# A change to a kernel

A Trainium2 kernel in raw Bass. Each change is traced through the code before it is run; then its result is given, and at the end why.

## The inputs

From the reference program:

~~~python
kernel_name = 'mk_cond_resid_d1_seqx_r2_4b7b71'
_drawn_inputs = setup_inputs
def setup_inputs(seed: int=0):
    np.random.seed(seed)
    _w = jnp.asarray
    def _rec_inputs():
        import jax
        import jax.numpy as jnp
        _rk = jax.random.key(seed)
        x = -0.000125 + 0.9999 * jax.random.normal(jax.random.fold_in(_rk, 1), (16, 512, 512), jnp.float32)
        _lenS = 512 - jax.random.randint(jax.random.fold_in(_rk, 7), (16,), 0, max(1, 512 // 4) + 1, jnp.int32)
        _lenS2 = 512 - jax.random.randint(jax.random.fold_in(_rk, 8), (16,), 0, max(1, 512 // 4) + 1, jnp.int32)
        itok_B_0_7 = jax.random.randint(jax.random.fold_in(_rk, 11), (16,), 0, 8, jnp.int32)
        return (x, itok_B_0_7)
    x, itok_B_0_7 = _rec_inputs()
    def _L0_cond_setup():
        import jax, jax.numpy as jnp
        import numpy as np
        IN, HID, OUT, PART, E = (512, 2048, 512, 128, 8)
        B, N = (16, 1024)
        key = jax.random.key(seed)
        ks = jax.random.split(key, 8)
        s1 = 1.0 / np.sqrt(IN)
        s2 = 1.0 / np.sqrt(HID)
        return {'x': jax.random.normal(ks[0], (B, N, IN), dtype=jnp.float32), 'indices': jax.random.randint(ks[1], (B,), 0, E, dtype=jnp.int64), 'W1': jax.random.uniform(ks[2], (IN, HID), jnp.float32, -s1, s1), 'b1': jax.random.uniform(ks[3], (HID,), jnp.float32, -s1, s1), 'W2': jax.random.uniform(ks[4], (HID, OUT - PART), jnp.float32, -s2, s2), 'b2': jax.random.uniform(ks[5], (OUT - PART,), jnp.float32, -s2, s2), 'We': jax.random.uniform(ks[6], (E, HID, PART), jnp.float32, -s2, s2), 'be': jax.random.uniform(ks[7], (E, PART), jnp.float32, -s2, s2)}
    _L0_cond_all = _L0_cond_setup()
    _L0_cond_in = {k: v for k, v in _L0_cond_all.items() if k in ('W1', 'b1', 'W2', 'b2', 'We', 'be')}
    del _L0_cond_all
    return {'x': x, 'itok_B_0_7': itok_B_0_7, 'L0_cond_W1': _L0_cond_in['W1'], 'L0_cond_b1': _L0_cond_in['b1'], 'L0_cond_W2': _L0_cond_in['W2'], 'L0_cond_b2': _L0_cond_in['b2'], 'L0_cond_We': _L0_cond_in['We'], 'L0_cond_be': _L0_cond_in['be']}
def setup_inputs(seed=0):
    import zlib
    import numpy as np
    out = dict(_drawn_inputs(seed))
    spreads = {}
    factors = {'L0_cond_b1': 6.363, 'L0_cond_b2': 4.872, 'L0_cond_be': 8.0}
    for name, (base, spread) in spreads.items():
        noise = np.random.default_rng([zlib.crc32(name.encode()), seed]).standard_normal(out[name].shape)
        drawn = base * np.exp(spread * noise) if base else spread * noise
        out[name] = jnp.asarray(drawn.astype(out[name].dtype))
    for name, factor in factors.items():
        out[name] = (out[name] * factor).astype(out[name].dtype)
    return out
~~~

## The kernel

This version passes the check below. Parts that the changes do not touch are left out, as marked.

~~~python
from contextlib import ExitStack
import concourse.bass as bass
from concourse import mybir
P = 128
B, N, IN, HID, OUT = 16, 512, 512, 2048, 512
PART, E = 128, 8
SHARED = OUT - PART
NH = N // 2
KC = IN // P
KH = KC // 2
HT = HID // P
OT = OUT // P
ST = SHARED // P
D = 4
C = HT // D
# ... lines 16 to 18 left out
PLAIN = 2
# ... lines 20 to 56 left out
def build(nc, x, idx, w1, w1f, w2, w2p, w2o, we, b1, b2, be, out):
    with ExitStack() as ctx:
        def sb(name, shape, dt):
            return ctx.enter_context(nc.sbuf_tensor(name, shape, dt))
        def sem(name):
            return ctx.enter_context(nc.semaphore(name))
# ... lines 63 to 69 left out
        w2_sums = sb("w2_sums", [P, 2, D, 4, 2, P], F16)
# ... lines 71 to 88 left out
        all_e_max = sb("all_e_max", [P, E], BF16)
# ... lines 90 to 102 left out
        e_scale = sb("e_scale", [P, 1], F32)
        out_inv = sb("out_inv", [P, 2], F32)
        scale = sb("scale", [P, 2, 2], F32)
        inv = sb("inv", [P, 2, 2], F32)
        undo1 = sb("undo1", [P, 2, D], F32)
        undo2 = sb("undo2", [P, 2, 2], F32)
        banks = ctx.enter_context(nc.psum_tensor("banks", [P, 2, 2, NH], F32))
        out_ps = ctx.enter_context(nc.psum_tensor("out_ps", [P, 2, N], F32))
        q_ps = ctx.enter_context(nc.psum_tensor("q_ps", [P, 4, 2, NH], F32))
        tops = q_ps[:, 3, 1]
        w1_tops, w2_tops, first_x_tops = tops[:, 0:D], tops[:, D:2 * D], tops[:, 2 * D:2 * D + KC]
        x_tops, e_tops, all_e_tops = tops[:, 12:14], tops[:, 14:15], tops[:, 16:16 + E]
        xy = out_ps[:, 1].rearrange("p (j n) -> p j n", j=2)
        late_x_tops = xy[:, 0, 0:2]
        heads = out_ps[:, 0].rearrange("p (j n) -> p j n", j=2)
        x_loaded = [sem("x_loaded_even"), sem("x_loaded_odd")]
        first_x_loaded = [sem(f"first_x_loaded{k}") for k in range(2)]
        w1_loaded = [sem(f"w1_loaded{d}") for d in range(D)]
        w1_rest_loaded = sem("w1_rest_loaded")
        w1_reloaded = sem("w1_reloaded")
        w2_reloaded = sem("w2_reloaded")
        w2_loaded = [sem(f"w2_loaded{d}") for d in range(D)]
# ... lines 125 to 131 stand in the diff
        ones_set = sem("ones_set")
        first_x_max_done = sem("first_x_max_done")
        first_x_all_done = sem("first_x_all_done")
        x_max_read = sem("x_max_read")
        x_max_done = sem("x_max_done")
        x_all_done = sem("x_all_done")
        w1_max_done = sem("w1_max_done")
        w1_all_done = sem("w1_all_done")
        w2_max_done = sem("w2_max_done")
        w2_all_done = sem("w2_all_done")
        e_max_done = sem("e_max_done")
        e_all_done = sem("e_all_done")
        all_e_max_done = sem("all_e_max_done")
        all_e_all_done = sem("all_e_all_done")
        all_e_step = sem("all_e_step")
        all_e_scaled = sem("all_e_scaled")
        first_step = sem("first_step")
        first_h_scaled = sem("first_h_scaled")
        x_step = sem("x_step")
        e_step = sem("e_step")
        x_scaled = sem("x_scaled")
        w1_scaled = sem("w1_scaled")
        w2_scaled = sem("w2_scaled")
        e_scaled = sem("e_scaled")
# ... lines 156 to 210 left out
        out_ready = [sem(f"out_ready{o}") for o in range(OT)]
        def place(r, part):
            return h_ring[:, r, part].rearrange("p a n -> p (a n)").bitcast(F32)
        def w1_raw(d):
            if d == 2:
                return x_raw[:, 1].rearrange("p k n -> p (k n)")
            if d == 3:
                return t_sum[:, :, :, :].rearrange("p a k n -> p (a k n)")
            return place(d, 1)
        s_sum = place(1, 1)
        w2_s_sum = t_sum[:, :, :, :].rearrange("p a k n -> p (a k n)").rearrange("p (g k n) -> p g k n", g=2, k=4)
        def w2_raw(d):
            if d < 2:
                raw = w2_sums[:, :, :, :, :, :].rearrange("p a d k j c -> p (a d k j c)").bitcast(F32)
                return raw[:, d * C * SHARED:(d + 1) * C * SHARED]
            return place(0, 1)[:, :C * SHARED] if d == 3 else kept[:, :, :, :].rearrange("p k j n -> p (k j n)")
        eh_raw = t_sum[:, :, :, :].rearrange("p a k n -> p (a k n)").rearrange("p (g k n) -> p g k n", g=2, k=4)
        es = e_raw[:, :, :].rearrange("p d n -> p (d n)").bitcast(F16).rearrange("p (a d n) -> p a d n", a=2, d=D)
        kept_xy = h_ring[:, :, :, :, :].rearrange("p r s a n -> p (r s a n)").bitcast(F32).rearrange(
            "p (q n) -> p q n", q=8)[:, :, 3 * NH:]
        KEPT_A, KEPT_B, KEPT_57 = slice(0, 2), slice(4, 6), slice(1, 5, 3)
        def s4_place(t, d, n):
# ... lines 233 to 238 stand in the diff
            if i in T_OF:
                return t_sum[:, T_OF[i]]
            return {P1: x_block(par, 0, 0), P2: x_block(par, 1, 0), P3: x_block(par, 1, 1)}[i]
        first_x = [t[:, :, :, :].rearrange("p i k n -> p (i k n)")[:, :KC * N].rearrange("p (k n) -> p k n", k=KC)
                   for t in (x_hi, x_lo)]
        def first_bank(n):
            if n % RING == 3:
                return out_ps[:, 0]
            bank = banks[:, n % RING] if n % RING < 2 else q_ps[:, 2]
            return bank.rearrange("p j n -> p (j n)")
        def flat(t, d, a, n):
            return t[:, d, a:a + n].rearrange("p a k j c -> p (a k j c)")
        def u_block(d, i, n):
            return u[:, d % 2, AT[i, n]]
        def u_flat(d):
            return u[:, d % 2].rearrange("p a j n -> p (a j n)")
        def u_tile(t, c):
            i, j = c // 2, c % 2
            a, z = AT[i, 0], AT[i, 1]
            return t[:, a:z + 1:z - a, j]
        def full(b):
            return not isinstance(b, int) or b >= FULL
        def first_full(b):
            return isinstance(b, int) and b == FULL
        def half_number(b, half):
            return 2 * (b - FULL) + half
        def plain(b):
            return isinstance(b, int) and b < PLAIN
        def group_free(engine, b, d):
            if d < D - 1:
                engine.wait_ge(l2_done, (D - 1) * b + d + 1)
            elif plain(b):
                engine.wait_ge(plain_summed, OT * b + OT)
            else:
                engine.wait_ge(q_summed, 4 * (b - PLAIN) + 4)
        def u_free(engine, b, d):
            if isinstance(b, int) and D * b + d - 2 < D * PLAIN:
                engine.wait_ge(h_lo_done, D * b + d - 1)
            else:
                engine.wait_ge(ht_lo_done, D * (b - PLAIN) + d - 1)
        def h_free(engine, b, d):
            if d >= 2:
                group_free(engine, b, d - 2)
            elif not (isinstance(b, int) and b == 0):
# ... lines 283 to 287 left out
        def _(sp):
# ... lines 289 to 295 left out
            def load_expert(b, par, after=None):
                e = sp.value_load(idx[0:1, bass.ds(b, 1)], min_val=0, max_val=E - 1)
                if after is not None:
                    sp.wait_ge(e_lo_done, after)
                sp.dma_start(e_raw[:, :, :].rearrange("p d n -> p (d n)"),
                             we[bass.ds(e, 1)].rearrange("a p n -> (a p) n")).then_inc(e_loaded, 16)
                sp.dma_start(be_sb[:, par:par + 1],
                             be[bass.ds(e, 1)].rearrange("a p n -> (a p) n")).then_inc(e_loaded, 16)
            def load_half(b, half, par=None):
                e = sp.value_load(idx[0:1, bass.ds(b, 1)], min_val=0, max_val=E - 1)
                if par is not None:
                    e_next = sp.value_load(idx[0:1, bass.ds(b + 1, 1)], min_val=0, max_val=E - 1)
# ... lines 308 to 314 left out
                sp.dma_start(eh_raw[:, :, 0:2].rearrange("p g k n -> p g (k n)"),
                             we[bass.ds(e, 1), :, v].rearrange("a p (g n) -> (a p) g n", g=2)).then_inc(eh_loaded, 16)
                if par is not None:
# ... lines 318 to 328 left out
            def reload_w1(d):
                if d > 0:
                    sp.wait_ge(s_lo_done, d)
                sp.dma_start(s_sum, w1[d]).then_inc(w1_reloaded, 16)
# ... lines 333 to 348 left out
                sp.dma_start(x_raw[:, 0, KH * k:KH * (k + 1)], x[0, :, KH * k:KH * (k + 1)]
                             ).then_inc(first_x_loaded[k], 16)
                sp.dma_start(w1_raw(0)[:, half * k:half * (k + 1)], w1f[:, half * k:half * (k + 1)]
                             ).then_inc(w1_rest_loaded if k else w1_loaded[0], 16)
            load_w1(1)
            sp.dma_start(b1_sb[:, :], b1).then_inc(b1_loaded, 16)
            load_w1(2)
            load_w1(3)
            load_w2(0)
            load_w2(1)
            load_w2(2)
            sp.wait_ge(w1_max_done, D)
            sp.wait_ge(first_l1_done, C)
            load_w2(3)
            load_expert(0, 0)
            sp.dma_start(b2_sb[:, :], b2).then_inc(b2_loaded, 16)
            sp.wait_ge(w1_lo_done, 3)
            for k in range(KC):
                load_x(1, 1, k)
            reload_w1(0)
            reload_w1(1)
            load_expert(1, 1, D)
            reload_w1(2)
# ... lines 372 to 380 stand in the diff
            load_expert(2, 0, 2 * D)
            reload_w2(0)
            reload_w2(1)
            store(1, 1, 0)
            store(1, 1, 1)
            reload_x(3, 1, 0)
            store(1, 1, 2)
            reload_x(3, 1, 1)
            store(1, 1, 3)
            reload_x(3, 1, 2)
            reload_x(3, 1, 3)
            e = sp.value_load(idx[0:1, FULL:FULL + 1], min_val=0, max_val=E - 1)
            sp.wait_ge(residual_done, FULL - 1)
            load_bias(e, 1)
            full_batch(3, 1)
            full_batch(4, 0)
            with sp.Fori(0, B // 2 - 3) as pair:
                full_batch(2 * pair + 5, 1)
                full_batch(2 * pair + 6, 0)
            full_batch(B - 1, 1, True)
            sp.wait_ge(q_mixed, 6 * (B - 1 - PLAIN) + 1)
            sp.dma_start(out[B - 1, 0, :, :NH], x_raw[:, 1, 0, :NH]).then_inc(out_stored[0], 16)
            for o in (1, 2, 3):
                store(B - 1, 1, o)
            sp.wait_ge(out_ready[0], B)
            sp.dma_start(out[B - 1, 0, :, NH:], x_raw[:, 1, 0, NH:]).then_inc(out_stored[0], 16)
            for o in range(OT):
                sp.wait_ge(out_stored[o], 16 * B if o > 0 else 16 * B + 16)
        @block.gpsimd
# ... lines 410 to 418 stand in the diff
                act.wait_ge(x_scaled, 1)
                nc.scalar.activation(first_x[0][:, k], x_raw[:, 0, k], ACT.Copy,
                                     scale=scale[:, 0, 0:1]).then_inc(first_x_hi, 1)
            def x_split(b, par, i):
                if i in T_OF:
                    act.wait_ge(t_added, 4 * (b - 1) + T_READY[i])
                if isinstance(b, int) and b == 1:
                    act.wait_ge(first_l1_done, HT)
                else:
                    act.wait_ge(l1_done, OPS * (strassen(b, 0) - 1) + i + 1)
                act.wait_ge(x_scaled, b + 1)
                nc.scalar.activation(x_hi[:, i], x_operand(par, i), ACT.Copy,
                                     scale=scale[:, par, 0:1]).then_inc(x_hi_done, 1)
            def w1_split(d, a=0, n=4):
                act.wait_ge(w1_scaled, d if d > 0 else D)
                if d == 0:
                    act.wait_ge(w1_reloaded, 16)
                raw = w1_raw(d) if d > 0 else s_sum
                nc.scalar.activation(flat(w1_hi, d, a, n), raw[:, a * BLOCK:(a + n) * BLOCK], ACT.Copy,
                                     scale=w1_scale[:, d:d + 1]).then_inc(w1_hi_done, 1)
            def s_split(d):
                act.wait_ge(s_added, 4 * d + 4)
                act.wait_ge(first_l1_done, C * d + C)
                nc.scalar.activation(flat(w1_hi, d, 3, 4), s_sum, ACT.Copy,
                                     scale=w1_scale[:, d:d + 1]).then_inc(s_hi_done, 1)
            def h_split(b, par, d):
                if isinstance(b, int) and b == 0:
                    act.wait_ge(first_h_scaled, 1)
                    act.wait_ge(first_gelu_done, C * d + C)
                else:
                    act.wait_ge(gelu_done, strassen(b, d) + 1)
                h_free(act, b, d)
                n = 3 * N if full(b) else C * N
                nc.scalar.activation(h_ring[:, d % 2, 0, 0, :n], u_flat(d)[:, :n], ACT.Copy,
                                     scale=scale[:, par, 1:2]).then_inc(h_hi_done, 1)
            def ht_split(b, par, d):
                if plain(b):
# ... lines 456 to 469 stand in the diff
            def q_keep(b, par):
                if plain(b):
                    return
                act.wait_ge(q_summed, 4 * (b - PLAIN) + 1)
                if not (isinstance(b, int) and b == PLAIN):
                    act.wait_ge(out_ready[1], b)
                nc.scalar.activation(u_mix[:, :], q_ps[:, 0, 0], ACT.Copy, scale=undo2[:, par, 0:1]).then_inc(q_kept, 1)
            def w2_split(d):
                act.wait_ge(w2_scaled, 1)
                nc.scalar.activation(w2_hi[:, d].rearrange("p c n -> p (c n)"), w2_raw(d), ACT.Copy,
                                     scale=w2_scale[:, :]).then_inc(w2_hi_done, 1)
            def e_split(b, d):
                act.wait_ge(e_scaled, b + 1)
                if not (isinstance(b, int) and b == 0):
                    if d < D - 1 or plain(b - 1):
                        group_free(act, b - 1, d)
                    else:
                        act.wait_ge(o_summed, 2 * (b - 1 - PLAIN) + 2)
                nc.scalar.activation(e_hi[:, d].rearrange("p c n -> p (c n)"), e_raw[:, d], ACT.Copy,
                                     scale=e_scale[:, :]).then_inc(e_hi_done, 1)
            def eh_split(b, half):
                act.wait_ge(eh_loaded, 32 * half_number(b, half) + 32)
                if first_full(b):
                    act.wait_ge(all_e_scaled, 1)
# ... lines 494 to 497 left out
            def s1_split(half):
                act.wait_ge(es_added, 4 * half + 1)
                for g in range(2):
                    done = nc.scalar.activation(s1_place(w2_hi, 2 * half + g, 1)[:, 0],
                                                eh_raw[:, g, 3].rearrange("p (j n) -> p j n", j=2), ACT.Copy,
                                                scale=w2_scale[:, :])
                done.then_inc(s1_hi_done, 1)
            def es_split(b, half):
                n = half_number(b, half)
                act.wait_ge(es_added, 4 * n + 3)
                if first_full(b) and half == 0:
# ... lines 509 to 518 left out
            def xy_keep(b, par, late):
                k = b - FULL
                act.wait_ge(xy_summed, 4 * k + (2 if late else 1))
                if not first_full(b):
# ... lines 523 to 526 left out
            def residual(b, par):
                if isinstance(b, int) and b == 0:
# ... lines 529 to 532 left out
                if full(b):
# ... lines 534 to 540 left out
            def keep(b, d, k):
                s = strassen(b, d)
                first = isinstance(b, int) and s == 0
# ... lines 544 to 556 left out
            def gelus(b, par, d):
                s = strassen(b, d)
                un = undo1[:, par, d:d + 1]
                act.wait_ge(c22_added, s + 1)
                for j in range(2):
                    t = u_block(d, 1, 1)[:, j]
                    nc.scalar.activation(t, t, ACT.Gelu, scale=un, bias=b1_sb[:, C * d + 2 + j:C * d + 3 + j])
                act.wait_ge(l1_done, OPS * s + P4 + 1)
                u_free(act, b, d)
                for j in range(2):
                    done = nc.scalar.activation(u_block(d, 1, 0)[:, j], banks[:, BANK_A, j], ACT.Gelu, scale=un,
                                                bias=b1_sb[:, C * d + 2 + j:C * d + 3 + j])
                done.then_inc(c21_read, 1)
            def last_gelus(b, par, d):
                s = strassen(b, d)
                un = undo1[:, par, d:d + 1]
                act.wait_ge(c12_added, s + 1)
                for j in range(2):
                    t = u_tile(u[:, d % 2], j)
                    done = nc.scalar.activation(t, t, ACT.Gelu, scale=un,
                                                bias=b1_sb[:, C * d + j:C * d + j + 1])
                done.then_inc(gelu_done, 1)
            def full_batch(b, par, last=False):
                for i in (P4,) if first_full(b) else (P5, P7, P4):
                    x_split(b, par, i)
                keep(b, 0, 0)
                h_split(b - 1, 1 - par, 3)
                x_split(b, par, P3)
                keep(b, 0, 1)
# ... lines 586 to 596 stand in the diff
                keep(b, 1, 1)
                residual(b, par)
                keep(b, 1, 2)
                ht_split(b, par, 0)
                gelus(b, par, 1)
                last_gelus(b, par, 1)
                keep(b, 2, 0)
                h_split(b, par, 1)
                eh_split(b, 1)
# ... lines 606 to 615 stand in the diff
                es_split(b, 1)
                keep(b, 3, 1)
                xy_keep(b, par, True)
                keep(b, 3, 2)
                ht_split(b, par, 2)
                gelus(b, par, 3)
                if not last:
                    x_split(b + 1, 1 - par, P1)
                    x_split(b + 1, 1 - par, P2)
                last_gelus(b, par, 3)
                if not last:
                    x_split(b + 1, 1 - par, P6)
            def batch(b, par, last=False, sums=False, w2_s=False):
                keep(b, 0, 0)
                h_split(b - 1, 1 - par, 3)
                if isinstance(b, int) and b == 1:
                    w2_split(3)
                    e_split(0, 3)
                keep(b, 0, 1)
                ht_split(b - 1, 1 - par, 3)
                keep(b, 0, 2)
                if sums:
                    s_split(1)
                if w2_s:
                    w2_s_split(0)
                gelus(b, par, 0)
                last_gelus(b, par, 0)
# ... lines 643 to 652 left out
                if w2_s:
                    w2_s_split(1)
                gelus(b, par, 1)
                last_gelus(b, par, 1)
# ... lines 657 to 666 left out
                gelus(b, par, 2)
                last_gelus(b, par, 2)
# ... lines 669 to 678 left out
                gelus(b, par, 3)
# ... lines 680 to 682 left out
                last_gelus(b, par, 3)
                if isinstance(b, int) and b == 1:
# ... lines 685 to 724 left out
            batch(2, 0, w2_s=True)
# ... lines 726 to 735 left out
        def _(dve):
            def top(to, of):
                return nc.vector.tensor_reduce(to, of, AX.X, ALU.max, apply_absolute_value=True)
# ... lines 739 to 748 left out
            def first_x_top(k):
                dve.wait_ge(first_x_loaded[k // KH], 16)
                top(first_x_max[:, k:k + 1], x_raw[:, 0, k]).then_inc(first_x_max_done, 1)
# ... lines 752 to 754 left out
            def x_top(b, par, loads):
                dve.wait_ge(x_loaded[par], 64 * loads)
                top(x_max[:, 0:1], x_raw[:, par].rearrange("p k n -> p (k n)")).then_inc(x_max_read, 1)
                dve.wait_ge(x_max_read, b)
                h_top(b)
            def e_top(b):
                dve.wait_ge(e_loaded, 32 * (b + 1))
                top(e_max[:, :], e_raw[:, :, :].rearrange("p d n -> p (d n)")).then_inc(e_max_done, 1)
            def w1_top(d):
# ... lines 764 to 766 left out
                top(w_max[:, d:d + 1], w1_raw(d)).then_inc(w1_max_done, 1)
            def w2_top(d):
                dve.wait_ge(w2_loaded[d], 16)
                top(w_max[:, D + d:D + d + 1], w2_raw(d)).then_inc(w2_max_done, 1)
            def x_scales(b, par):
                base = 2 * b - 2
                dve.wait_ge(x_all_done, b + 1)
                of = late_x_tops if full(b - 1) else x_tops
                nc.vector.tensor_scalar(exps[:, :], of.bitcast(I32), EXP_MASK, None, ALU.bitwise_and
                                        ).then_inc(x_step, 1)
                dve.wait_ge(x_step, base + 1)
                nc.vector.tensor_scalar(inv[:, par].bitcast(I32), exps[:, :], EXP_MIN, -float(TOP_SUMS << 23),
                                        ALU.max, ALU.add).then_inc(x_step, 1)
                dve.wait_ge(x_step, base + 2)
                nc.vector.tensor_scalar(scale[:, par].bitcast(I32), inv[:, par].bitcast(I32), -1.0, float(254 << 23),
                                        ALU.mult, ALU.add)
                if full(b):
                    nc.vector.tensor_scalar(undo2[:, par], out_inv[:, :], inv[:, par, 1:2], None, ALU.mult)
                nc.vector.tensor_scalar(undo1[:, par], w1_inv[:, :], inv[:, par, 0:1], None, ALU.mult
                                        ).then_inc(x_scaled, 1)
            def e_scales(b, par):
                dve.wait_ge(e_all_done, b + 1)
                power(e_tops, e_exps[:, :], out_inv[:, 1:2], e_scale[:, :], TOP, e_step, 2 * b)
                nc.vector.tensor_scalar(undo2[:, par], out_inv[:, :], inv[:, par, 1:2], None, ALU.mult
# ... lines 791 to 798 stand in the diff
                dve.wait_ge(all_e_step, 1)
                nc.vector.tensor_tensor(all_e_top[:, :], all_e_top[:, :], w2_top_all[:, :], ALU.max
                                        ).then_inc(all_e_step, 1)
                dve.wait_ge(all_e_step, 2)
                dve.wait_ge(e_scaled, FULL)
                power(all_e_top[:, :], e_exps[:, :], out_inv[:, 1:2], all_e_scale[:, :], TOP_SUMS, all_e_step, 2
                      ).then_inc(all_e_scaled, 1)
            def first_x_scale():
                dve.wait_ge(first_x_all_done, 1)
                nc.vector.tensor_reduce(first_top[:, :], first_x_tops, AX.X, ALU.max).then_inc(first_step, 1)
                dve.wait_ge(first_step, 1)
                power(first_top[:, :], exps[:, 0:1], inv[:, 0, 0:1], scale[:, 0, 0:1], TOP_SUMS, first_step, 1
                      ).then_inc(x_scaled, 1)
            def w1_scales(d, base):
                dve.wait_ge(w1_all_done, 1 if d == 1 else D)
                power(w1_tops[:, d:d + 1], w_exps[:, :], w1_inv[:, d:d + 1], w1_scale[:, d:d + 1], TOP_SUMS,
                      first_step, base)
                nc.vector.tensor_scalar(undo1[:, 0, d:d + 1], w1_inv[:, d:d + 1], inv[:, 0, 0:1], None, ALU.mult
                                        ).then_inc(w1_scaled, 1)
            def first_h_top():
                base = 5
                dve.wait_ge(w1_max_done, D)
                nc.vector.tensor_reduce(w1_top_all[:, :], w_max[:, :D], AX.X, ALU.max).then_inc(first_step, 1)
# ... lines 822 to 824 left out
                top(h_base[:, :], b1_sb[:, :])
# ... lines 826 to 844 left out
            def add_t(b, par):
                b11, b12, b21, b22 = (x_block(par, k, n) for k in (0, 1) for n in (0, 1))
                base = 4 * (b - 1)
                if isinstance(b, int) and b == 1:
                    dve.wait_ge(w1_lo_done, D)
                elif isinstance(b, int) and b == PLAIN:
                    dve.wait_ge(x_lo_done, OPS * (b - 1))
                elif isinstance(b, int) and b == PLAIN + 1:
# ... lines 853 to 864 left out
            def w1_split(d, a=0, n=4):
                dve.wait_ge(w1_hi_done, a // 2 + 1 if d == 1 else d + 1 if d > 0 else D + 1)
                raw = w1_raw(d) if d > 0 else s_sum
                split_lo(flat(w1_lo, d, a, n), raw[:, a * BLOCK:(a + n) * BLOCK], w1_scale[:, d:d + 1],
# ... lines 869 to 894 left out
            def h_split(b, d, par):
                dve.wait_ge(h_hi_done, D * b + d + 1)
                n = 3 * N if full(b) else C * N
                split_lo(h_ring[:, d % 2, 0, 1, :n], u_flat(d)[:, :n], scale[:, par, 1:2],
                         h_ring[:, d % 2, 0, 0, :n]).then_inc(h_lo_done, 1)
            def add_ht(b, d):
# ... lines 901 to 903 left out
                base = 4 * (D * (b - PLAIN) + d)
# ... lines 905 to 912 left out
            def ht_split(b, d, par):
                if plain(b):
                    return
                dve.wait_ge(ht_hi_done, D * (b - PLAIN) + d + 1)
# ... lines 917 to 923 left out
            def add_es(b, half):
# ... lines 925 to 930 left out
                if first_full(b):
# ... lines 932 to 965 left out
            def w2_s_split(half):
                dve.wait_ge(w2_s_hi_done, half + 1)
                hi, lo = (w2_sums[:, a, 2 * half:2 * half + 2].rearrange("p d k j c -> p (d k j c)") for a in (0, 1))
# ... lines 969 to 987 left out
            def finish(b, par, o):
                if plain(b):
                    dve.wait_ge(plain_summed, OT * b + o + 1)
                else:
                    dve.wait_ge(o_summed, 2 * (b - PLAIN) + o - 1)
# ... lines 993 to 997 left out
            def mix(b, par, bank):
# ... lines 999 to 1002 left out
                k = b - PLAIN
# ... lines 1004 to 1014 left out
                elif bank == 1:
# ... lines 1016 to 1020 left out
                elif bank == 2:
# ... lines 1022 to 1032 left out
            def mix_c12(b, par):
                if plain(b):
                    return
                k = b - PLAIN
# ... lines 1037 to 1078 left out
            def take_p3(b, par):
                k, c12 = b - FULL, r_tiles(par)[1]
                dve.wait_ge(q_summed, 4 * (b - PLAIN) + 4)
# ... lines 1082 to 1084 left out
            def full_batch(b, par, loads=None):
                sure = full(b - 1)
                for i in (P4,) if first_full(b) else (P5, P7, P4):
# ... lines 1088 to 1137 left out
                if loads is not None:
                    x_top(b + 1, 1 - par, loads)
# ... lines 1140 to 1142 left out
                if loads is not None:
                    x_scales(b + 1, 1 - par)
                ht_split(b, 2, par)
                if loads is not None:
                    x_split(b + 1, 1 - par, P1)
                c12(b, 3)
                if loads is not None:
                    x_split(b + 1, 1 - par, P2)
                    add_t(b + 1, 1 - par)
                    x_split(b + 1, 1 - par, P6)
            def batch(b, par, loads=None, sums=False, w2_s=False):
                c11(b, 0)
                h_split(b - 1, 3, 1 - par)
                if isinstance(b, int) and b == 1:
                    w2_split(3)
                    e_split(0, 3)
                add_ht(b - 1, 3)
                if w2_s:
                    all_e_tops_of(6)
                if not sums:
                    e_top(b)
                if sums:
                    add_s(1)
                if w2_s:
                    add_w2_s(0)
                c22(b, 0)
                ht_split(b - 1, 3, 1 - par)
                if sums:
# ... lines 1171 to 1186 stand in the diff
                e_split(b, 1)
                if sums:
                    add_s(2)
                if w2_s:
                    add_w2_s(1)
                c22(b, 1)
                ht_split(b, 0, par)
                mix(b - 1, 1 - par, 1)
                if sums:
                    s_split(2)
                if w2_s:
                    w2_s_split(1)
# ... lines 1199 to 1204 stand in the diff
                finish(b - 1, 1 - par, 3)
                c11(b, 2)
                mix(b - 1, 1 - par, 3)
                h_split(b, 1, par)
                add_ht(b, 1)
                e_split(b, 2)
                e_split(b, 3)
                if sums:
                    add_s(3)
                c22(b, 2)
                if sums:
                    all_e_tops_of(2)
                ht_split(b, 1, par)
# ... lines 1218 to 1227 stand in the diff
                    x_scales(b + 1, 1 - par)
                add_ht(b, 2)
                if loads is not None:
                    add_t(b + 1, 1 - par)
                c22(b, 3)
                ht_split(b, 2, par)
                if sums:
                    all_e_tops_of(4)
                if loads is not None:
                    x_split(b + 1, 1 - par, P1)
                    x_split(b + 1, 1 - par, P2)
                c12(b, 3)
                if loads is not None:
                    for i in (P6, P5, P7):
                        x_split(b + 1, 1 - par, i)
                if isinstance(b, int) and b == 1:
                    x_split(b + 1, 1 - par, P4)
                    x_split(b + 1, 1 - par, P3)
                    all_e_tops_of(5)
            nc.vector.memset(ones[:, :], 1.0).then_inc(ones_set, 1)
            for k in range(KC):
                first_x_top(k)
            first_x_scale()
# ... lines 1251 to 1279 left out
            x_top(1, 1, 1)
# ... lines 1281 to 1293 left out
            batch(2, 0, 2, w2_s=True)
# ... lines 1295 to 1317 left out
        def _(pe):
# ... lines 1319 to 1322 left out
            def first_group():
                raw = w1_raw(0).rearrange("p (k c m) -> p k c m", k=KC, c=C)
                for k in range(KC):
# ... lines 1326 to 1328 left out
                    for c in range(C):
                        last = nc.tensor.matmul(first_bank(c), raw[:, k, c], x_raw[:, 0, k],
# ... lines 1331 to 1333 left out
                        if k == 0 and c == 2:
                            pe.wait_ge(first_x_max_done, KC)
                            total(first_x_tops, first_x_max[:, :]).then_inc(first_x_all_done, 1)
                        if k == KH and c == 0:
                            w1_total(1)
            def first_layer1(d, c):
# ... lines 1340 to 1342 left out
                elif c == 0:
# ... lines 1344 to 1352 left out
            def layer1(b, d, i):
                s = strassen(b, d)
                begun = not (isinstance(b, int) and s == 0)
                if isinstance(b, int) and b == 1:
# ... lines 1357 to 1383 left out
            def plain_unit(b, d, o, c):
# ... lines 1385 to 1387 left out
                if first and not (isinstance(b, int) and b == 0):
                    pe.wait_ge(out_ready[o], b)
                elif first and o == 2:
# ... lines 1391 to 1401 left out
            def product_unit(b, d, i):
                bank, n = Q_PLACE[i]
                if d == 0 and n == 0:
                    if not (isinstance(b, int) and b == PLAIN):
                        if bank < 3:
                            pe.wait_ge(q_taken, 3 * (b - 1 - PLAIN) + bank + 1)
                        elif not full(b):
                            pe.wait_ge(out_ready[0], b)
                    elif bank < 2:
                        pe.wait_ge(out_ready[bank], b)
                if d == 0 and i == P1 and not (isinstance(b, int) and b == PLAIN):
                    pe.wait_ge(q_kept, b - PLAIN)
                part = 0 if i in (P1, P2, P3) else 1
                k, t = H_BLOCK[i]
                for j in range(2):
# ... lines 1417 to 1419 left out
                    else:
                        hi, lo = (w2_sums[:, a, d, W2_SUM[i], j] for a in (0, 1))
                    at = (2 * AT[k, t] + j) * NH
                    opens = d == 0 and j == 0 and i in Q_OPENS and not (full(b) and i == P3)
# ... lines 1424 to 1428 left out
            def mixed_unit(b, d, i):
                k, begun = b - FULL, not first_full(b)
                half, opens = 0, False
                if i in HALF_A:
# ... lines 1433 to 1439 left out
                    elif opens:
                        pe.wait_ge(xy_kept, 2 * k + 2)
                        if not (isinstance(b, int) and b == B - 1):
                            pe.wait_ge(x_scaled, b + 2)
                elif i in HALF_B:
# ... lines 1445 to 1451 left out
                elif i == P3:
# ... lines 1453 to 1470 left out
                if i == P5 and d % 2 == 0 and first_full(b):
                    pe.wait_ge(s1_lo_done, d // 2 + 1)
                part = 0 if i in (P1, P2, P3) else 1
                for j in range(2):
                    if i in (P1, P2):
                        hi, lo = (t[:, d, (0 if i == P1 else 2) + j] for t in (e_hi, e_lo))
                    elif i == P3:
                        hi, lo = (s4_place(t, d, 1)[:, 0, j] for t in (w2_hi, w2_lo))
                    elif i == P5:
                        hi, lo = (s1_place(t, d, 1)[:, 0, j] for t in (w2_hi, w2_lo))
                    elif i == P4:
# ... lines 1482 to 1491 left out
                elif i in (P5, P6) and d % 2 == 1:
                    done.then_inc(xy_summed, 1)
                elif i == P2 and d == D - 1:
                    done.then_inc(r_summed, 1)
                return done
            def full_unit(b, d, unit, units):
# ... lines 1498 to 1502 left out
                if unit == of_t[0]:
                    pe.wait_ge(ht_lo_done, D * (b - PLAIN) + d + 1)
                done = mixed_unit(b, d - back, i) if pair else product_unit(b, d, i)
                if unit == len(units) - 1 and d < D - 1:
                    done.then_inc(l2_done, 1)
            def layer2(b, d, unit):
                if full(b):
                    return full_unit(b, d, unit, ODD if d % 2 else EVEN)
                if plain(b):
                    if unit == 0:
                        pe.wait_ge(h_lo_done, D * b + d + 1)
                        if b == 0:
                            pe.wait_ge(w2_lo_done, d + 1)
                    done, end = plain_unit(b, d, unit // C, unit % C), OT * C - 1
                else:
                    end = sum(Q_UNITS) - 1
                    if unit == 0:
                        pe.wait_ge(h_lo_done, D * b + d + 1)
                    if unit == 2:
                        pe.wait_ge(ht_lo_done, D * (b - PLAIN) + d + 1)
                        if isinstance(b, int) and b == PLAIN:
                            pe.wait_ge(w2_s_lo_done, d // 2 + 1)
                    if unit < 6:
                        done = product_unit(b, d, (P1, P2, P6, P5, P7, P4)[unit])
                    elif unit < end:
                        done = plain_unit(b, d, 2 + (unit - 6) // C, (unit - 6) % C)
# ... lines 1529 to 1534 stand in the diff
                if unit == end and d < D - 1:
                    done.then_inc(l2_done, 1)
            def total(to, of, start=True):
                return nc.tensor.matmul(to, ones[:, :P], of, start=start, stop=True, skip_group_check=True)
            def w1_total(d):
                pe.wait_ge(w1_max_done, 1 if d == 1 else D)
                total(w1_tops[:, d:d + 1], w_max[:, d:d + 1]).then_inc(w1_all_done, 1)
            def x_total(b):
                pe.wait_ge(x_max_done, b + 1)
                if full(b - 1):
                    pe.wait_ge(xy_kept, 2 * (b - 1 - FULL) + 2)
                    total(late_x_tops, x_max[:, :]).then_inc(x_all_done, 1)
                else:
                    total(x_tops, x_max[:, :], b <= PLAIN).then_inc(x_all_done, 1)
            def e_total(b):
                pe.wait_ge(e_max_done, b + 1)
                total(e_tops, e_max[:, :], isinstance(b, int) and b <= PLAIN).then_inc(e_all_done, 1)
            def step(b, d, last=False):
                b2, d2 = (b, d - LAG) if d >= LAG else (b - 1, d - LAG + D)
                unit = 0
                for i in range(OPS):
                    layer1(b, d, i)
                    if d == D - 1 and i == (P7 if full(b) else P6) and not last:
                        x_total(b + 1)
                    for _ in range((UNITS if plain(b2) else FULL_UNITS[d2 % 2] if full(b2) else Q_UNITS)[i]):
                        layer2(b2, d2, unit)
# ... lines 1561 to 1569 stand in the diff
                    first_layer1(1, c)
                    if c == 1:
                        x_total(0)
                        for d in (2, 3, 0):
                            w1_total(d)
                for c in range(C):
                    first_layer1(2, c)
                for c in range(C):
                    first_layer1(3, c)
                    if c == 0:
                        pe.wait_ge(w2_max_done, D)
                        total(w2_tops, w_max[:, D:2 * D]).then_inc(w2_all_done, 1)
                    if c == 2:
                        e_total(0)
                for unit in range(OT * C):
                    layer2(0, 0, unit)
                x_total(1)
                for unit in range(OT * C):
                    layer2(0, 1, unit)
            pe.wait_ge(ones_set, 1)
            for _ in range(WARM):
                nc.tensor.matmul(out_ps[:, 1, :N // 2], ones[:, :P], ones[:, :], start=True, stop=True)
            first_batch()
# ... lines 1593 to 1604 left out
def kernel(x, itok_B_0_7, L0_cond_W1, L0_cond_b1, L0_cond_W2, L0_cond_b2, L0_cond_We, L0_cond_be):
# ... lines 1606 to 1621 left out
    arrays = {
# ... lines 1623 to 1628 left out
        "w2o": by_group(np.asarray(L0_cond_W2)[:, 2 * P:]).reshape(2, 2, P, C * P).transpose(0, 2, 1, 3).reshape(2, P, HID // 2),
        "we": by_group(L0_cond_We).transpose(0, 2, 1, 3, 4, 5).reshape(E, P, HID),
        "b1": by_group(np.asarray(L0_cond_b1).reshape(HID, 1)).transpose(1, 0, 2, 3, 4).reshape(P, HT),
        "b2": np.asarray(L0_cond_b2).reshape(ST, P).T,
        "be": np.asarray(L0_cond_be).reshape(E, P, 1),
# ... lines 1634 to 1642 left out
~~~

## The check

Each version is built for the chip and then run in the instruction-level simulator with its race detector on. The run must end, and the outputs must be finite and agree with the reference within bounds. A version can fail by a data race, a semaphore race, a deadlock, NaN or inf, wrong values, a read of memory that it has not written, or a refusal by the build. The simulator fills memory that was never written with NaN and refuses most reads of bytes that still belong to an earlier tile. The race detector takes semaphore waits and drains, with what follows from them, as order. Queue order serves between TensorE's matmuls and transposes, except in the row-tile case below; on another engine it does not order a compute instruction's write after an earlier compute instruction's read, whatever the distance. It also counts as data races, when nothing orders them, two engines on one PSUM bank and 32-partition quadrant, reads included; two matmuls from different row tiles of one tiling mode into one bank and quadrant; and two Pool instructions in which different Q7 cores both read or both write the same 16 partitions, the cores being counted from each operand's start partition. A wait on an engine's compute instruction covers its earlier compute instructions. Most reads of SBUF or PSUM bytes last written under another tensor's name are refused, padding included.

## Change 1, to the kernel above

~~~diff
--- before.py
+++ after.py
@@ -125,7 +125,7 @@
         e_loaded = sem("e_loaded")
         b1_loaded = sem("b1_loaded")
         b2_loaded = sem("b2_loaded")
-        all_e_loaded = sem("all_e_loaded")
+        all_e_loaded = [sem("all_e_loaded_even"), sem("all_e_loaded_odd")]
         eh_loaded = sem("eh_loaded")
         be_loaded = sem("be_loaded")
         out_stored = [sem(f"out_stored{o}") for o in range(OT)]
@@ -233,6 +233,9 @@
             return t[:, d:d + n, 0:2, P:2 * P]
         def s1_place(t, d, n):
             return t[:, d:d + n, 0:2, 2 * P:3 * P]
+        def all_e_raw(e):
+            raw = w2_sums[:, :, :, :, :, :].rearrange("p a d k j c -> p (a d k j c)").bitcast(F32)
+            return raw[:, (e % 2) * HID:(e % 2 + 1) * HID]
         def x_block(par, kh, nh):
             return x_raw[:, par, KH * kh:KH * (kh + 1), NH * nh:NH * (nh + 1)]
         def x_operand(par, i):
@@ -372,9 +375,9 @@
             store(0, 0, 0)
             store(0, 0, 1)
             reload_x(2, 0, 0)
+            reload_w1(3)
             store(0, 0, 2)
             reload_x(2, 0, 1)
-            reload_w1(3)
             store(0, 0, 3)
             reload_x(2, 0, 2)
             reload_x(2, 0, 3)
@@ -410,9 +413,9 @@
         def _(pool):
             pool.wait_ge(w2_lo_done, D)
             for e in range(E):
-                if e > 0:
-                    pool.wait_ge(all_e_max_done, e)
-                nc.gpsimd.dma_start(place(0, 1), we[e]).then_inc(all_e_loaded, 16)
+                if e > 1:
+                    pool.wait_ge(all_e_max_done, e - 1)
+                nc.gpsimd.dma_start(all_e_raw(e), we[e]).then_inc(all_e_loaded[e % 2], 16)
         @block.scalar
         def _(act):
             def first_x_split(k):
@@ -456,14 +459,13 @@
                     return
                 act.wait_ge(ht_added, 4 * (D * (b - PLAIN) + d) + 4)
                 if d % 2 == 0:
-                    if isinstance(b, int) and b == PLAIN and d == 0:
-                        act.wait_ge(all_e_max_done, E)
-                    elif full(b) and not (first_full(b) and d == 0):
+                    if full(b) and not (first_full(b) and d == 0):
                         act.wait_ge(t_freed, 2 * (b - FULL) + d // 2)
                 nc.scalar.activation(h_ring[:, d % 2, 1, 0], u_flat(d), ACT.Copy,
                                      scale=scale[:, par, 1:2]).then_inc(ht_hi_done, 1)
             def w2_s_split(half):
                 act.wait_ge(w2_s_added, 4 * half + 4)
+                act.wait_ge(all_e_max_done, E)
                 nc.scalar.activation(w2_sums[:, 0, 2 * half:2 * half + 2].rearrange("p d k j c -> p (d k j c)"),
                                      w2_s_sum.rearrange("p g k n -> p (g k n)"), ACT.Copy, scale=w2_scale[:, :]
                                      ).then_inc(w2_s_hi_done, 1)
@@ -586,11 +588,11 @@
                 keep(b, 0, 2)
                 eh_split(b, 0)
                 ht_split(b - 1, 1 - par, 3)
-                if first_full(b):
-                    s1_split(0)
                 gelus(b, par, 0)
                 last_gelus(b, par, 0)
                 keep(b, 1, 0)
+                if first_full(b):
+                    s1_split(0)
                 h_split(b, par, 0)
                 es_split(b, 0)
                 q_keep(b - 1, 1 - par)
@@ -606,10 +608,10 @@
                 keep(b, 2, 1)
                 ht_split(b, par, 1)
                 keep(b, 2, 2)
+                gelus(b, par, 2)
+                last_gelus(b, par, 2)
                 if first_full(b):
                     s1_split(1)
-                gelus(b, par, 2)
-                last_gelus(b, par, 2)
                 keep(b, 3, 0)
                 h_split(b, par, 2)
                 xy_keep(b, par, False)
@@ -791,8 +793,8 @@
                                         ).then_inc(e_scaled, 1)
             def all_e_tops_of(*experts):
                 for e in experts:
-                    dve.wait_ge(all_e_loaded, 16 * e + 16)
-                    top(all_e_max[:, e:e + 1], place(0, 1)).then_inc(all_e_max_done, 1)
+                    dve.wait_ge(all_e_loaded[e % 2], 16 * (e // 2) + 16)
+                    top(all_e_max[:, e:e + 1], all_e_raw(e)).then_inc(all_e_max_done, 1)
             def all_e_scales():
                 dve.wait_ge(all_e_all_done, 1)
                 nc.vector.tensor_reduce(all_e_top[:, :], all_e_tops, AX.X, ALU.max).then_inc(all_e_step, 1)
@@ -1171,16 +1173,14 @@
                     s_split(1)
                     e_top(b)
                 if w2_s:
+                    all_e_tops_of(7)
                     w2_s_split(0)
-                    all_e_tops_of(7)
                 c12(b, 0)
                 if sums:
                     all_e_tops_of(0)
                 c11(b, 1)
                 h_split(b, 0, par)
                 e_scales(b, par)
-                if w2_s:
-                    all_e_scales()
                 add_ht(b, 0)
                 mix(b - 1, 1 - par, 0)
                 e_split(b, 0)
@@ -1199,6 +1199,8 @@
                 c12(b, 1)
                 if sums:
                     all_e_tops_of(1)
+                if w2_s:
+                    all_e_scales()
                 mix(b - 1, 1 - par, 2)
                 mix_c12(b - 1, 1 - par)
                 finish(b - 1, 1 - par, 2)
@@ -1218,10 +1220,10 @@
                 if sums:
                     s_split(3)
                 c12(b, 2)
+                if loads is not None:
+                    x_top(b + 1, 1 - par, loads)
                 if sums:
                     all_e_tops_of(3)
-                if loads is not None:
-                    x_top(b + 1, 1 - par, loads)
                 c11(b, 3)
                 h_split(b, 2, par)
                 if loads is not None:
@@ -1529,6 +1531,7 @@
                     else:
                         if d == 0:
                             pe.wait_ge(e_scaled, b + 1)
+                            pe.wait_ge(all_e_scaled, 1)
                         elif d == 1:
                             pe.wait_ge(x_scaled, b + 2)
                         done = product_unit(b, d, P3)
@@ -1561,9 +1564,10 @@
                         unit += 1
                 if d == 0 and not full(b):
                     e_total(b)
-                    if b == PLAIN:
-                        pe.wait_ge(all_e_max_done, E)
-                        total(all_e_tops, all_e_max[:, :]).then_inc(all_e_all_done, 1)
+                if d == 1 and isinstance(b, int) and b == PLAIN:
+                    pe.wait_ge(all_e_max_done, E)
+                    pe.wait_ge(e_scaled, b + 1)
+                    total(all_e_tops, all_e_max[:, :]).then_inc(all_e_all_done, 1)
             def first_batch():
                 first_group()
                 for c in range(C):
~~~

### Trace

1. The hunks, in order:
   - `all_e_loaded` becomes two semaphores, by parity.
   - `all_e_raw(e)` is added: two 2048-element F32 buffers inside `w2_sums`.
   - SP: `reload_w1(3)` moves before `store(0,0,2)`.
   - Pool: DMAs go to `all_e_raw(e)` and wait for `all_e_max_done >= e - 1`.
   - ACT: `ht_split` loses its `all_e_max_done` wait and `w2_s_split` gains one. `s1_split(0)` and `s1_split(1)` move later.
   - DVE: `all_e_tops_of` reads the new place. Expert 7 moves before `w2_s_split(0)`, `all_e_scales()` moves after `c12(b,1)`, and `x_top` moves before expert 3.
   - PE: P3 of the half-plain batch gains `all_e_scaled`. The all-expert total moves from d=0 to d=1 and waits for `e_scaled`.

2. Size and name. `w2_sums` is 2·4·4·2·128 F16 = 8192 elements = 16384 bytes, or 4096 F32. The slices are 0:2048 and 2048:4096, which fits exactly. DMA writer and DVE reader both use the tensor `w2_sums`, so no foreign name is read.

3. Do the loads destroy `w2_raw(0)` and `w2_raw(1)`, F32 0:1536 and 1536:3072 of the same tensor? Pool first does `pool.wait_ge(w2_lo_done, D)`. The lo split for d=3 is in batch 1 and follows the ACT split in `w2_split`. The raw loads themselves were awaited in `w2_top`. All earlier accesses are ordered.

4. Buffer reuse by trips. e=0 and e=1 go out together, to disjoint halves and separate semaphores. e=2 waits for count 1, the top of expert 0. e=4 waits for 3, the top of expert 2. e=7 waits for 6, the top of expert 5. Experts are topped in order 0 to 7, so count e-1 always means that expert e-2 was read.

5. Can two DMAs fill one semaphore? The top of e waits for `16 * (e // 2) + 16`: 16, 16, 32, 32, up to 64, 64. The DMA of e+2 is issued only after the top of e, which waited for the full count. The Trainium skill's DMA page warns of two in-flight DMAs on one semaphore; here one per semaphore is in flight.

6. `w2_s_split` overwrites the expert buffers. The ACT hi write is `w2_sums[:, 0, ...]`, the even buffer. It now waits for `all_e_max_done` 8, covering experts 6 and 7. The DVE lo write lands in a=1, the odd buffer, after `w2_s_hi_done`, hence also after top 7. Queue order alone would not serve for this write after read, but the chain through ACT does.

7. Does that ACT wait deadlock? DVE in batch 2 runs c11, h_split, top 6, e_top(2), add_w2_s(0), c22(2,0), then top 7, and only then `w2_s_split(0)`. ACT has already issued keeps 0 to 2 and h_split(1,3) when it waits. The old DVE order, with 7 after the split, would have locked; the new one does not.

8. The removed wait in `ht_split(2,0)` protected `place(0, 1)` from expert reads. Its remaining earlier tenants are `w1_raw(0)`, whose readers SP waited for before `load_w2(3)`, and `w2_raw(3)`. ACT and DVE read it in batch 1, and ACT now waits for `ht_added` 4, a later DVE increment that covers the DVE reads. The DVE lo write follows `ht_hi_done`. Nothing printed still loads experts there.

9. The moved PE total writes bank `q_ps[:, 3]`. DVE reads `e_tops` in that bank in `e_scales(2)`. `pe.wait_ge(e_scaled, b + 1)` is 3, incremented by the `undo2` instruction after that read. That closes the bank conflict before the total.

10. Does `start=True` in step(2,1) break an open group? The printed calls `layer2(0,0)` and `layer2(0,1)` before the steps fit LAG = 2, so step(2,1) carries layer2(1,3), a plain batch. The `out_ready[bank]` waits for banks 0 and 1 in `product_unit` suggest that plain outputs do not use bank 3, though `plain_unit`'s placing is left out. Batch 2's products begin in step(2,2).

11. DVE then reads `all_e_tops` in bank 3. Which PE write follows? P3 at d=0; its existing `e_scaled` and `x_scaled` waits fit it being the product beside the tops. The new `pe.wait_ge(all_e_scaled, 1)` precedes it. P3 opens with start, clearing bits, so x_total(3) without start in step(2,3) overwrites as before.

12. Circular wait? PE at the end of step(2,1) needs top 7 and e_scales(2). e_scales needs e_total(2), issued at the end of step(2,0), and c11(2,1), fed by layer 1 already issued. `all_e_scales` comes after c12(2,1), fed by the same step, and needs only that total. P3 in step(2,2) is later. No cycle appears.

13. `all_e_scales` rewrites `e_exps` and `out_inv[:, 1:2]`. `dve.wait_ge(e_scaled, FULL)` covers the earlier reads. x_scales(3) reads `out_inv` after `x_all_done` 4, incremented by PE after it waited for `all_e_scaled`. The same-engine read after write is thus ordered by semaphores.

14. SP: `reload_w1(3)` waits for `s_lo_done` 3, from DVE s_split(2), before `finish(0,2)` in batch 1. It depends on no store of o=2, so the move cannot lock. x_top(2) waits for `reload_x(2,0,3)`, behind `store(0,0,3)`; finish(0,3) precedes c11(1,2), hence x_top. `all_e_tops_of(3)` behind it only delays Pool.

15. ACT `s1_split(0)` now follows both gelus of (3,0). If the DVE lo split waited for `s1_hi_done` before c22(3,0) or c12(3,0), this would lock. Those DVE lines are left out. It still precedes `es_split(b, 0)`, and `s1_split(1)` still precedes `es_split(b, 1)`, so guards built on the later ACT splits still cover its reads. The printed PE wait on `s1_lo_done` is in layer 2, which lags layer 1 by two groups. No printed cycle exists.

16. The destinations of `reload_w2` are also left out, so an overlap with the expert buffers cannot be shown.

17. Weighing: no printed line yields a fault. The riskiest new access is the expert loads and tops inside `w2_sums`, closed by `act.wait_ge(all_e_max_done, E)` and the Pool waits. The second is the bank 3 read of `all_e_tops`, closed by `pe.wait_ge(all_e_scaled, 1)`. The residual risk is a deadlock around the moved `s1_split`. The forecast is a pass.

Verdict before the run: it passes the check (chance of passing: 80 in 100).

### Result

The version passed the check. It also gave the right result on a Trainium2 chip.

## Why change 1 passed

A near version deadlocked:

~~~text
DeadlockException: Deadlock detected!
simulate(): machine quiescent with 46 timeline(s) still parked — deadlock:
  core 0 I-167: parked on SemWait { wait: SyncWait { sync_type: semaphore, id: 178, ant_name: Some("w2_s_lo_done"), wait_mode: sem_ge_imm, wait_value: Some(1), wait_reg: None }, receive_overhead_ns: 0 }
  core 0 I-2526: parked on SemWait { wait: SyncWait { sync_type: semaphore, id: 177, ant_name: Some("w2_s_hi_done"), wait_mode: sem_ge_imm, wait_value: Some(1), wait_reg: None }, receive_overhead_ns: 7 }
[cut]
~~~

From that version to this one:

~~~diff
--- before.py
+++ after.py
@@ -1174,6 +1174,6 @@
                     e_top(b)
                 if w2_s:
+                    all_e_tops_of(7)
                     w2_s_split(0)
-                    all_e_tops_of(7)
                 c12(b, 0)
                 if sums:
~~~

The riskiest spot is the reuse of `w2_sums` in batch 2. The expert loads now land there, and `w2_s_split(0)` later writes the finished sums over them. On ACT the hi write is held by `act.wait_ge(all_e_max_done, E)`, so it needs all eight expert maxima. On DVE the lo write is held by `dve.wait_ge(w2_s_hi_done, half + 1)`. That keeps the overwrite behind every expert read. It also means that DVE must produce the eighth maximum before it waits for ACT.

Here `all_e_tops_of(7)` stands before `w2_s_split(0)` on DVE. The count reaches 8, ACT writes and raises `w2_s_hi_done` to 1, and DVE goes on.

The near version had the two calls the other way round. DVE then waited for `w2_s_hi_done` 1 with only seven maxima done, and the eighth stood behind that wait. The message shows I-2526 parked on exactly that wait, and I-167 on `w2_s_lo_done` 1. The ACT wait for 8 is likely in the part that is cut.

The rule comes from the code and the message: an in-order engine must issue the increment that another engine needs before it waits for that engine's answer. The chip also gave the right result for the passing version; the near version on a chip is not run.

The trace in hindsight. The forecast was right. Steps 6 and 7 decided it: the wait for 8 orders the overwrite, and step 7 foresaw that the reverse DVE order locks, as the near version's run shows. The recount holds: 4096 F32 in two halves of 2048, semaphore waits of 16 to 64 by parity, and `ht_added` 4 and `e_scaled` 3. Step 10 rested partly on a guess about where `plain_unit` places its outputs, step 15 on left-out DVE lines, and step 16 left the destinations of `reload_w2` open. The pass settles for this version that none of the three brings a fault that the check sees.

To carry over. When a buffer is moved so that a split on one engine must wait for all reads of it by another, check that the reading engine issues its last counted read before its own wait for that split.
